# A change to a kernel

A Trainium2 kernel in Tile. Each change is traced through the code before it is run; then its result is given, and at the end why.

## The inputs

From the reference program:

~~~python
kernel_name = 'mk_conv_preact_d4_conv_nchw128_3cdb8c'
~~~

The reference program's inputs, by name, type and shape:

~~~text
x: float32 [2, 128, 56, 56]
L0_conv_w_qkv: float32 [384, 128]
L0_conv_w_proj: float32 [128, 128]
L0_conv_b_proj: float32 [128]
L0_conv_ln_g: float32 [128]
L0_conv_ln_b: float32 [128]
L1_conv_weight: float32 [128, 128, 3, 3]
L1_conv_bias: float32 [128]
L2_conv_router_w: float32 [512, 8]
L2_conv_w1: float32 [8, 512, 2048]
L2_conv_w2: float32 [8, 1024, 512]
L3_conv_f_in_w: float32 [512, 128]
L3_conv_f_conv_w: float32 [256, 4]
L3_conv_f_conv_b: float32 [256]
L3_conv_f_xproj_w: float32 [40, 256]
L3_conv_f_dt_w: float32 [256, 8]
L3_conv_f_dt_b: float32 [256]
L3_conv_f_Alog: float32 [256, 16]
L3_conv_f_D: float32 [256]
L3_conv_f_out_w: float32 [128, 256]
L3_conv_b_in_w: float32 [512, 128]
L3_conv_b_conv_w: float32 [256, 4]
L3_conv_b_conv_b: float32 [256]
L3_conv_b_xproj_w: float32 [40, 256]
L3_conv_b_dt_w: float32 [256, 8]
L3_conv_b_dt_b: float32 [256]
L3_conv_b_Alog: float32 [256, 16]
L3_conv_b_D: float32 [256]
L3_conv_b_out_w: float32 [128, 256]
L3_conv_fuse_w: float32 [128, 256]
L3_conv_ln_w: float32 [128]
L3_conv_ln_b: float32 [128]
~~~

## The kernel

This version passes the check below. Parts that the changes do not touch are left out, as marked.

~~~python
from contextlib import ExitStack
import concourse.bass as bass
import concourse.tile as tile
from concourse import mybir
from concourse.masks import make_identity
from concourse._compat import with_exitstack
F32 = mybir.dt.float32
AF = mybir.ActivationFunctionType
ALU = mybir.AluOpType
AX = mybir.AxisListType
PSUM = bass.MemoryType.PSUM
EXP_LN = "natural_log_exp_and_others"
P = 128
NB = 2
# ... lines 15 to 17 left out
NBLK = N // BLK
# ... lines 19 to 116 left out
def agent_attention(net, wide=None, conv=None):
# ... lines 118 to 120 left out
    tiles = [(m, min(P, N - m)) for m in range(0, N, P)]
    with ExitStack() as ctx:
        one = ctx.enter_context(tc.tile_pool(name="l0_one", bufs=1))
        kq = ctx.enter_context(tc.tile_pool(name="l0_kq", bufs=3))
        work = ctx.enter_context(tc.tile_pool(name="l0_work", bufs=2))
# ... lines 126 to 334 left out
def short_attention(net, wide, conv):
# ... lines 336 to 339 left out
    tiles = [(m, min(P, N - m)) for m in range(0, N, P)]
    STEPS = len(tiles)
    SUM = 5
    with ExitStack() as ctx:
        one = ctx.enter_context(tc.tile_pool(name="l0_one", bufs=1))
        work = ctx.enter_context(tc.tile_pool(name="l0_work", bufs=2))
# ... lines 346 to 350 left out
            def tile(self, shape, dtype, name, tag):
                return bank(name)
# ... lines 353 to 368 left out
        ends = one.tile([P, 2, NB, NBLK], F32, name="ends")
        asum = one.tile([T, NB, NBLK, 4 * heads], F32, name="asum")
        conv.load(one.tile([P, N], F32, name="cw", tag="k1")[:, : 9 * P], banks)
# ... lines 372 to 437 left out
        class Block:
# ... lines 439 to 528 left out
            def divide(self):
# ... lines 530 to 532 left out
                nc.vector.tensor_reduce(ends[:, 0, self.m.b, self.k : self.k + 1], rec, AX.X, ALU.max)
                nc.vector.tensor_reduce(ends[:, 1, self.m.b, self.k : self.k + 1], rec, AX.X, ALU.min)
# ... lines 535 to 595 left out
        after = {
            4: "divide",
            6: "project",
            8: "measure",
            10: "normalize",
            13: "turn_back",
# ... lines 602 to 606 left out
        with tc.manual_schedule(engines={E.PE, E.Activation, E.DVE}):
# ... lines 608 to 663 left out
            for n, (v, op, cmp, limit) in enumerate(
                (
                    (ends[:, 0].rearrange("p b k -> p (b k)"), ALU.max, ALU.is_gt, 1e20),
                    (ends[:, 1].rearrange("p b k -> p (b k)"), ALU.min, ALU.is_lt, 1e-30),
                    (aflat, ALU.max, ALU.is_gt, 1e30),
                    (aflat, ALU.min, ALU.is_lt, 1e-20),
                )
            ):
                size = v.shape[0]
                nc.vector.tensor_reduce(worst[:size, n : n + 1], v, AX.X, op)
                nc.vector.tensor_single_scalar(bad[:size, n : n + 1], worst[:size, n : n + 1], limit, cmp)
            total = net.small.tile([P, 1], F32, name="bad_sum", tag="bad_sum")
            nc.vector.tensor_reduce(total, bad, AX.X, ALU.add)
            w_ps = bank("w_ps")
            nc.tensor.matmul(w_ps[0:1, 0:1], full[:, 0:1], total, start=True, stop=True)
            nc.vector.tensor_single_scalar(wide, w_ps[0:1, 0:1], 0.5, ALU.is_gt)
    return [0]
PAD = HW + 2
class Conv3x3:
    def __init__(self, net, keep):
        self.net = net
        self.wt = keep.tile([P, 9, P], F32, name="cwt")
        self.bias = net.column("L1_conv_bias")
        self.norms = {}
    def load(self, raw, ps):
        net = self.net
        w = raw.rearrange("f (c k) -> f c k", k=9)
        net.nc.gpsimd.dma_start(w, net.a["L1_conv_weight"].rearrange("f c i j -> f c (i j)"))
        for k in range(9):
            net.transposed(self.wt[:, k, :], w[:, :, k], ps, "mm")
    def norm(self, b, ps, tag):
        self.norms[b] = self.net.group_norm(b, ps, tag)
    def pad(self, b, pad, k):
        nc = self.net.nc
        p3 = pad.rearrange("c (h w) -> c h w", w=PAD)
        r0 = 1 + k * ROWS
        edges = [p3[:, r0 : r0 + ROWS, 0], p3[:, r0 : r0 + ROWS, PAD - 1]]
        if k == 0:
            edges.append(p3[:, 0, :])
        if k == NBLK - 1:
            edges.append(p3[:, PAD - 1, :])
        for edge in edges:
            nc.gpsimd.memset(edge, 0.0)
        self.net.normed(
            p3[:, r0 : r0 + ROWS, 1 : PAD - 1],
            self.net.xb(b, k).rearrange("c (h w) -> c h w", w=HW),
            self.norms[b],
        )
    def block(self, b, k, pad, acc):
        net, nc = self.net, self.net.nc
        p3 = pad.rearrange("c (h w) -> c h w", w=PAD)
        for n in range(9):
            i, j = divmod(n, 3)
            nc.tensor.matmul(
                acc[:, :BLK].rearrange("f (r w) -> f r w", w=HW),
                self.wt[:, n, :],
                p3[:, k * ROWS + i : k * ROWS + i + ROWS, j : j + HW],
                start=n == 0,
                stop=n == 8,
            )
        nc.vector.scalar_tensor_tensor(net.xb(b, k), acc[:, :BLK], self.bias, net.xb(b, k), ALU.add, ALU.add)
        net.take_stats(b, k)
SLOTS = 128
TILES = 32
class PatchExperts:
    def __init__(self, net, keep):
        self.net, self.keep = net, keep
        self.experts, self.hidden = 8, 1024
        self.half = HW // 2
        self.tok = self.half * self.half
        self.toks = NB * self.tok
        self.nt = self.toks // T
    def place(self, b, q):
        v = self.net.x[:, b, :].rearrange("c (h p w r) -> c p r h w", p=2, r=2, w=self.half)
        return v[:, q // 2, q % 2]
    def route(self, dram, wpool):
        net, nc, a = self.net, self.net.nc, self.net.a
        tc = net.tc
        experts, half, tok, toks, nt = self.experts, self.half, self.tok, self.toks, self.nt
        I32 = mybir.dt.int32
        keep = self.keep
        self.xd = dram.tile([toks, 512], F32, name="xd")
        self.os = dram.tile([TILES * SLOTS, 512], F32, name="os")
        with tc.tile_pool(name="l2_route", bufs=1) as one, tc.tile_pool(
            name="l2_route_ps", bufs=2, space=PSUM
        ) as ps:
            rw = one.tile([P, 4, experts], F32, name="rw")
            nc.gpsimd.dma_start(rw, a["L2_conv_router_w"].rearrange("(c q) e -> c q e", q=4))
            shape = [T, nt, experts]
            def wide(v):
                return v.unsqueeze(2).to_broadcast(shape)
            rank = one.tile([T, experts], F32, name="rank")
            for e in range(experts):
                nc.gpsimd.memset(rank[:, e : e + 1], float(experts - e))
            rank3 = rank.unsqueeze(1).to_broadcast(shape)
            before = one.tile([T, T], F32, name="before")
            nc.gpsimd.memset(before, 1.0)
            nc.gpsimd.affine_select(
                out=before, in_=before, compare_op=ALU.is_gt, fill=0.0, base=0, pattern=[[1, T]], channel_multiplier=-1
            )
            every = one.tile([T, P], F32, name="every")
            nc.gpsimd.memset(every, 1.0)
            step = one.tile([P, experts, nt], F32, name="step")
            nc.gpsimd.memset(step, 1.0)
            nc.gpsimd.memset(step[:, :, 0:1], 0.0)
            def count(name, n, by=1, down=0, parts=P):
                t = one.tile([parts, n], F32, name=name)
                nc.gpsimd.iota(
                    t, pattern=[[by, n]], base=0, channel_multiplier=down, allow_small_or_imprecise_dtypes=True
                )
                return t
            count_to = count("count_to", TILES)
            slot_of = count("slot_of", SLOTS, parts=T)
            token = count("token", nt, by=T, down=1, parts=T)
            most = -(-toks // SLOTS)
            floor = one.tile([P, most], F32, name="floor")
            nc.gpsimd.tensor_scalar(floor, count_to[:, :most], float(SLOTS), 0.0, ALU.mult, ALU.add)
            xq = wpool.tile([P, 4, 2 * self.hidden], F32, name="xq", tag="w1")
            lg = one.tile(shape, F32, name="lg")
            for b in range(NB):
                mr = net.group_norm(b, ps, "tr")
                for q in range(4):
                    net.normed(
                        xq[:, q, b * tok : (b + 1) * tok].rearrange("c (h w) -> c h w", w=half), self.place(b, q), mr
                    )
                l_ps = ps.tile([P, 512], F32, name="l_ps", tag="tr")
                some = range(b * nt // NB, (b + 1) * nt // NB)
                for n, t in enumerate(some):
                    for q in range(4):
                        nc.tensor.matmul(
                            l_ps[:T, n * experts : (n + 1) * experts],
                            xq[:, q, t * T : (t + 1) * T],
                            rw[:, q, :],
                            start=q == 0,
                            stop=q == 3,
                        )
                nc.vector.tensor_copy(
                    lg[:, some[0] : some[-1] + 1, :],
                    l_ps[:T, : len(some) * experts].rearrange("t (n e) -> t n e", e=experts),
                )
                for t in some:
                    tp = ps.tile([P, 512], F32, name="xt_ps", tag="tr")
                    for q in range(4):
                        nc.tensor.transpose(tp[:T, q * P : (q + 1) * P], xq[:, q, t * T : (t + 1) * T], net.ident)
                    xt = one.tile([T, 512], F32, name="xt", tag="xt", bufs=4)
                    nc.scalar.copy(xt, tp[:T, :])
                    nc.sync.dma_start(self.xd[t * T : (t + 1) * T, :], xt)
            pr = one.tile(shape, F32, name="pr")
            red = one.tile([T, nt], F32, name="red")
            nc.vector.tensor_reduce(red, lg, AX.X, ALU.max)
            nc.vector.tensor_tensor(pr, lg, wide(red), ALU.subtract)
            nc.scalar.activation(pr, pr, AF.Exp)
            sm = one.tile([T, nt], F32, name="sm")
            nc.vector.tensor_reduce(sm, pr, AX.X, ALU.add)
            nc.vector.reciprocal(sm, sm)
            nc.vector.tensor_tensor(pr, pr, wide(sm), ALU.mult)
            tops, hots = [], []
            for n in range(2):
                top = one.tile([T, nt], F32, name=f"top{n}")
                nc.vector.tensor_reduce(top, pr, AX.X, ALU.max)
                hot = one.tile(shape, F32, name=f"hot{n}")
                nc.vector.tensor_tensor(hot, pr, wide(top), ALU.is_equal)
                nc.vector.tensor_tensor(hot, hot, rank3, ALU.mult)
                lead = one.tile([T, nt], F32, name=f"lead{n}")
                nc.vector.tensor_reduce(lead, hot, AX.X, ALU.max)
                nc.vector.tensor_tensor(hot, hot, wide(lead), ALU.is_equal)
                if n == 0:
                    nc.vector.scalar_tensor_tensor(
                        pr.rearrange("t n e -> t (n e)"),
                        hot.rearrange("t n e -> t (n e)"),
                        -2.0,
                        pr.rearrange("t n e -> t (n e)"),
                        ALU.mult,
                        ALU.add,
                    )
                tops.append(top)
                hots.append(hot)
            both = one.tile(shape, F32, name="both")
            nc.vector.tensor_add(both, hots[0], hots[1])
            flat = both.rearrange("t n e -> t (n e)")
            tot = ps.tile([P, 512], F32, name="tot", tag="tr")
            nc.tensor.matmul(tot[:, : nt * experts], every, flat, start=True, stop=True)
            pre = ps.tile([P, 512], F32, name="pre", tag="tr")
            nc.tensor.matmul(pre[:T, : nt * experts], before, flat, start=True, stop=True)
            by_e = one.tile([P, experts, nt], F32, name="by_e")
            nc.vector.tensor_copy(by_e, tot[:, : nt * experts].rearrange("p (n e) -> p e n", e=experts))
            upto = one.tile([P, experts, nt], F32, name="upto")
            nc.vector.tensor_tensor_scan(
                upto.rearrange("p e n -> p (e n)"),
                step.rearrange("p e n -> p (e n)"),
                by_e.rearrange("p e n -> p (e n)"),
                0.0,
                ALU.mult,
                ALU.add,
            )
            over = one.tile([P, experts, most], F32, name="over")
            nc.vector.tensor_tensor(
                over,
                upto[:, :, nt - 1 : nt].to_broadcast([P, experts, most]),
                floor.unsqueeze(1).to_broadcast([P, experts, most]),
                ALU.is_gt,
            )
            tiles = one.tile([P, experts], F32, name="tiles")
# ... lines 867 to 872 stand in the diff
                ends.unsqueeze(1).to_broadcast([P, TILES, experts]),
                count_to.unsqueeze(2).to_broadcast([P, TILES, experts]),
                ALU.is_le,
            )
            whose = one.tile([P, TILES], F32, name="whose")
            nc.vector.tensor_reduce(whose, past, AX.X, ALU.add)
            self.whose = keep.tile([P, TILES], I32, name="whose_i")
            nc.vector.tensor_scalar_min(self.whose, whose, float(experts - 1))
            nc.vector.tensor_sub(upto, upto, by_e)
            start = one.tile([P, experts], F32, name="start")
            nc.vector.tensor_sub(start, ends, tiles)
            nc.vector.tensor_scalar_mul(start, start, float(SLOTS))
            slot = one.tile(shape, F32, name="slot")
            nc.vector.tensor_tensor(
                slot,
                pre[:T, : nt * experts].rearrange("t (n e) -> t n e", e=experts),
                upto[:T].rearrange("p e n -> p n e"),
                ALU.add,
            )
            nc.vector.tensor_tensor(slot, slot, start[:T].unsqueeze(1).to_broadcast(shape), ALU.add)
            total = one.tile([T, nt], F32, name="total")
            nc.vector.tensor_add(total, tops[0], tops[1])
            nc.vector.reciprocal(total, total)
            self.slots = []
            inv = ps.tile([P, 512], F32, name="inv", tag="tr")
            room = wpool.tile([P, self.hidden // P, 512], F32, name="room", tag="w2").rearrange("p j d -> p (j d)")
            is_slot = room[:T, : nt * SLOTS].rearrange("t (n s) -> t n s", s=SLOTS)
            what = room[:T, nt * SLOTS : nt * (SLOTS + 2 * TILES)].rearrange("t (n h j) -> t n h j", h=2, j=TILES)
            for n in range(2):
                nc.vector.tensor_tensor(hots[n], hots[n], slot, ALU.mult)
                at = one.tile([T, nt], F32, name=f"at{n}")
                nc.vector.tensor_reduce(at, hots[n], AX.X, ALU.add)
                at_i = keep.tile([T, nt], I32, name=f"at_i{n}")
                nc.vector.tensor_copy(at_i, at)
                self.slots.append(at_i)
                nc.vector.tensor_mul(tops[n], tops[n], total)
                tile_i = one.tile([T, nt], I32, name=f"tile_i{n}")
                nc.vector.tensor_single_scalar(tile_i, at_i, 7, ALU.logical_shift_right)
                tile_f = one.tile([T, nt], F32, name=f"tile_f{n}")
                nc.vector.tensor_copy(tile_f, tile_i)
                low = one.tile([T, nt], F32, name=f"low{n}")
                nc.vector.scalar_tensor_tensor(low, tile_f, -float(SLOTS), at, ALU.mult, ALU.add)
                nc.vector.tensor_tensor(
                    is_slot,
                    slot_of.unsqueeze(1).to_broadcast([T, nt, SLOTS]),
                    low.unsqueeze(2).to_broadcast([T, nt, SLOTS]),
                    ALU.is_equal,
                )
                by_tile = [T, nt, TILES]
                nc.vector.tensor_tensor(
                    what[:, :, 0, :],
                    count_to[:T].unsqueeze(1).to_broadcast(by_tile),
                    tile_f.unsqueeze(2).to_broadcast(by_tile),
                    ALU.is_equal,
                )
                nc.vector.tensor_tensor(
                    what[:, :, 1, :], what[:, :, 0, :], tops[n].unsqueeze(2).to_broadcast(by_tile), ALU.mult
                )
                nc.vector.tensor_tensor(
                    what[:, :, 0, :], what[:, :, 0, :], token.unsqueeze(2).to_broadcast(by_tile), ALU.mult
                )
                for t in range(nt):
                    nc.tensor.matmul(
                        inv[:, : 2 * TILES],
                        is_slot[:, t, :],
                        what[:, t].rearrange("t h j -> t (h j)"),
                        start=n == 0 and t == 0,
                        stop=n == 1 and t == nt - 1,
                    )
            self.whom = keep.tile([P, TILES], I32, name="whom")
            nc.vector.tensor_copy(self.whom, inv[:, :TILES])
            self.share = keep.tile([P, TILES], F32, name="share")
            nc.vector.tensor_copy(self.share, inv[:, TILES : 2 * TILES])
    def rows_of(self, out, table, at, limit):
        self.net.nc.gpsimd.indirect_dma_start(
            out=out,
            out_offset=None,
            in_=table,
            in_offset=bass.IndirectOffsetOnAxis(ap=at, axis=0),
            bounds_check=limit - 1,
            oob_is_err=False,
        )
    def run(self, wpool, work, ps):
        net, nc, a = self.net, self.net.nc, self.net.a
        experts, hidden, toks = self.experts, self.hidden, self.toks
        nj = hidden // P
        w1s = a["L2_conv_w1"].rearrange("e (c q) f -> e c q f", q=4)
        w2s = a["L2_conv_w2"].rearrange("e (j k) d -> e k j d", k=P)
        def weights(j):
            e = nc.sync.value_load(self.whose[0:1, j : j + 1], min_val=0, max_val=experts - 1)
            w1 = wpool.tile([P, 4, 2 * hidden], F32, name="w1", tag="w1")
            nc.sync.dma_start(w1, w1s[bass.ds(e, 1)].rearrange("o c q f -> (o c) q f"))
# ... lines 965 to 973 stand in the diff
            xc = work.tile([P, 4, SLOTS], F32, name="xs_c", tag="xs_c")
            nc.vector.tensor_copy(xc.rearrange("c q s -> c (q s)"), tp)
            he = work.tile([SLOTS, hidden], F32, name="he", tag="he")
            for c in range(2):
                parts = []
                for part in (1, 0):
                    h_ps = ps.tile([P, 512], F32, name="h_ps", tag="h", bufs=4)
                    f0 = part * hidden + c * 512
                    for q in range(4):
                        nc.tensor.matmul(h_ps, xc[:, q, :], w1[:, q, f0 : f0 + 512], start=q == 0, stop=q == 3)
                    parts.append(h_ps)
                sg = work.tile([SLOTS, 512], F32, name="sg", tag="sg")
                nc.scalar.activation(sg, parts[0], AF.Sigmoid)
                nc.vector.tensor_mul(he[:, c * 512 : (c + 1) * 512], parts[1], sg)
            return he
        def down(j, he, w2):
            ht = work.tile([P, nj, SLOTS], F32, name="ht", tag="ht")
            for c in range(2):
                tp = ps.tile([P, 512], F32, name="he_ps", tag="tr")
                for i in range(4):
                    f0 = (4 * c + i) * P
                    nc.tensor.transpose(tp[:, i * P : (i + 1) * P], he[:, f0 : f0 + P], net.ident)
                to = ht[:, 4 * c : 4 * c + 4, :].rearrange("k j s -> k (j s)")
                if c == 0:
                    nc.scalar.copy(to, tp)
                else:
                    nc.vector.tensor_copy(to, tp)
            o_ps = ps.tile([P, 512], F32, name="o_ps", tag="o")
            for i in range(nj):
                nc.tensor.matmul(o_ps, ht[:, i, :], w2[:, i, :], start=i == 0, stop=i == nj - 1)
# ... lines 1004 to 1017 stand in the diff
        for k in range(self.nt // NB):
            t = b * self.nt // NB + k
            gs = []
            for n in range(2):
                g = gathered(f"g{n}")
                self.rows_of(g, self.os, self.slots[n][:, t : t + 1], TILES * SLOTS)
                gs.append(g)
            nc.vector.tensor_add(gs[0], gs[0], gs[1])
            tp = bank("y_ps")
            for q in range(4):
                nc.tensor.transpose(
                    tp[:, q * T : (q + 1) * T], gs[0].rearrange("t (c q) -> t q c", q=4)[:, q, :], net.ident[:T, :T]
                )
            r0 = k * (T // half)
            for q in range(4):
                xv = self.place(b, q)[:, r0 : r0 + T // half, :]
                nc.vector.tensor_tensor(
                    xv, xv, tp[:, q * T : (q + 1) * T].rearrange("c (h w) -> c h w", w=half), ALU.add
                )
            net.take_stats(b, k)
def every_e(net, pool, n):
    t = pool.tile([P, n], F32, name="ones_e")
    net.nc.gpsimd.memset(t, 1.0)
    return t
MAMBA_STATES, MAMBA_RANK, MAMBA_TAPS = 16, 8, 4
POOLED = {"f": (1, 4, 6), "b": (1, 4)}
class MambaWeights:
    def __init__(self, net, one, nat, bank):
        nc, a = net.nc, net.a
        S, R, K = MAMBA_STATES, MAMBA_RANK, MAMBA_TAPS
        PAIRS = S // 2
        H = P // 2
        LOW = R + 2 * S
        class Banks:
            def tile(self, shape, dtype, name, tag):
                return bank(name)
        ps = Banks()
        class Way:
            pass
        ways = self.ways = []
        fw = nat.tile([P, 2, P], F32, name="fw")
        nc.scalar.dma_start(fw, a["L3_conv_fuse_w"].rearrange("o (m c) -> o m c", m=2))
        for n, d in enumerate("fb"):
            def of(name, d=d):
                return a[f"L3_conv_{d}_{name}"]
            w = Way()
            w.d = d
            w.pooled = POOLED[d]
            win = nat.tile([P, 4, P], F32, name=f"{d}_in", tag="nat_in")
            nc.scalar.dma_start(win, of("in_w").rearrange("(m o) c -> o m c", o=P))
            taps = nat.tile([P, 2, K], F32, name=f"{d}_conv", tag="nat_conv")
            nc.scalar.dma_start(taps, of("conv_w").rearrange("(m p) k -> p m k", p=P))
            w.conv = one.tile([P, 2, K, P], F32, name=f"{d}_conv_t")
            w.gate = one.tile([P, 2, P], F32, name=f"{d}_gate_t")
            for m in range(2):
                scaled = nat.tile([P, K, P], F32, name=f"{d}_scaled", tag="nat_scaled")
                for k in range(K):
                    nc.vector.tensor_scalar_mul(scaled[:, k, :], win[:, m, :], taps[:, m, k : k + 1])
                    net.transposed(w.conv[:, m, k, :], scaled[:, k, :], ps, "mm")
                net.transposed(w.gate[:, m, :], win[:, 2 + m, :], ps, "mm")
            xp = nat.tile([LOW, 2, P], F32, name=f"{d}_xp", tag="nat_xp")
            nc.scalar.dma_start(xp, of("xproj_w").rearrange("o (m c) -> o m c", m=2))
            w.xp_t = one.tile([P, 2, LOW], F32, name=f"{d}_xp_t")
            dw = nat.tile([P, 2, R], F32, name=f"{d}_dw", tag="nat_dw")
            nc.scalar.dma_start(dw, of("dt_w").rearrange("(m p) r -> p m r", p=P))
            w.dt_t = one.tile([R, 2, P], F32, name=f"{d}_dt_t")
            ow = nat.tile([P, 2, P], F32, name=f"{d}_ow", tag="nat_ow")
            nc.scalar.dma_start(ow, of("out_w").rearrange("o (m c) -> o m c", m=2))
            w.out_t = one.tile([P, 2, P], F32, name=f"{d}_out_t")
            ft = nat.tile([P, P], F32, name=f"{d}_ft", tag="nat_ft")
            net.transposed(ft, fw[:, n, :], ps, "mm")
            for m in range(2):
                net.transposed(w.xp_t[:, m, :], xp[:, m, :], ps, "mm")
                net.transposed(w.dt_t[:, m, :], dw[:, m, :], ps, "mm")
                o_ps = ps.tile([P, 512], F32, name="fo_ps", tag="mm")
                nc.tensor.matmul(o_ps[:, :P], ow[:, m, :], ft, start=True, stop=True)
                nc.vector.tensor_copy(w.out_t[:, m, :], o_ps[:, :P])
            w.A = one.tile([P, PAIRS, 4], F32, name=f"{d}_A")
            for s in range(2):
                src = of("Alog").rearrange("(q c) (j s) -> s c j q", c=H, s=2)
# ... lines 1098 to 1122 left out
def mamba_pair(net, out, wts, combine):
# ... lines 1124 to 1138 left out
    with ExitStack() as ctx:
        work = ctx.enter_context(tc.tile_pool(name="l3_work", bufs=2))
        dram = ctx.enter_context(tc.tile_pool(name="l3_dram", bufs=3, space=bass.MemoryType.DRAM))
# ... lines 1142 to 1390 left out
        for n, blk in enumerate(blocks):
# ... lines 1392 to 1413 left out
            else:
                before = blocks[n - 1]
# ... lines 1416 to 1419 left out
                book(at + 14, lambda blk=blk, before=before: silu(blk, before))
# ... lines 1421 to 1442 left out
        fetches, waiting = [], []
# ... lines 1444 to 1494 left out
def layers(tc, a, out, wide, attention):
    with ExitStack() as ctx:
        net = Net(ctx, tc, a)
        keep = ctx.enter_context(tc.tile_pool(name="keep2", bufs=1, side="right"))
        with tc.tile_pool(name="l1_keep", bufs=1) as taps:
            conv = Conv3x3(net, taps)
            done = attention(net, wide, conv)
            dram = ctx.enter_context(tc.tile_pool(name="l2_dram", bufs=1, space=bass.MemoryType.DRAM))
            experts = PatchExperts(net, keep)
            one = ctx.enter_context(tc.tile_pool(name="l3_one", bufs=1, side="right"))
            with tc.tile_pool(name="l2_w", bufs=2) as wpool:
                with tc.tile_pool(name="l1_ps", bufs=2, space=PSUM) as ps, tc.tile_pool(name="l1", bufs=2) as nat:
                    if 0 not in done:
                        conv.load(nat.tile([P, 9 * P], F32, name="cw"), ps)
                    for b in range(NB):
                        if b not in done:
                            pad = wpool.tile([P, 4, 2048], F32, name=f"pad{b}", tag="w1").rearrange("p q f -> p (q f)")
# ... lines 1512 to 1517 left out
                    experts.route(dram, wpool)
                    wts = MambaWeights(net, one, nat, lambda name: ps.tile([P, 512], F32, name=name, tag="mm"))
                with tc.tile_pool(name="l2_work", bufs=2, reuse_waits="tile") as work, tc.tile_pool(
                    name="l2_ps", bufs=2, space=PSUM
                ) as ps:
                    experts.run(wpool, work, ps)
        mamba_pair(net, out, wts, experts.combine)
@with_exitstack
def network(ctx: ExitStack, tc: tile.TileContext, a: dict, out: bass.AP):
    keep = ctx.enter_context(tc.tile_pool(name="keep", bufs=1))
    wide = keep.tile([1, 1], mybir.dt.int32, name="wide")
    layers(tc, a, out, wide, short_attention)
    with tc.If(tc.nc.values_load(wide[0:1, 0:1], min_val=0, max_val=1) > 0):
# ... lines 1531 to 1551 left out
~~~

## The check

Each version is built for the chip and then run in the instruction-level simulator with its race detector on. The run must end, and the outputs must be finite and agree with the reference within bounds. A version can fail by a data race, a semaphore race, a deadlock, NaN or inf, wrong values, a read of memory that it has not written, or a refusal by the build. The simulator fills memory that was never written with NaN and refuses most reads of bytes that still belong to an earlier tile. Tile gives a tile its slot at its first write; tiles of one tag take their slots in the order in which the code first writes them, while other ready work may be reordered; a deadlock over slots is found when the kernel is built. The race detector takes semaphore waits and drains, with what follows from them, as order. Queue order serves between TensorE's matmuls and transposes, except in the row-tile case below; on another engine it does not order a compute instruction's write after an earlier compute instruction's read, whatever the distance. It also counts as data races, when nothing orders them, two engines on one PSUM bank and 32-partition quadrant, reads included; two matmuls from different row tiles of one tiling mode into one bank and quadrant; and two Pool instructions in which different Q7 cores both read or both write the same 16 partitions, the cores being counted from each operand's start partition. A wait on an engine's compute instruction covers its earlier compute instructions. Most reads of SBUF or PSUM bytes last written under another tensor's name are refused, padding included.

## Change 1, to the kernel above

~~~diff
--- before.py
+++ after.py
@@ -867,6 +867,10 @@
             nc.vector.tensor_reduce(tiles, over, AX.X, ALU.add)
             ends = one.tile([P, experts], F32, name="ends")
             nc.vector.tensor_tensor_scan(ends, every_e(net, one, experts), tiles, 0.0, ALU.mult, ALU.add)
+            self.fewest = -(-toks // SLOTS)
+            more = keep.tile([1, 1], I32, name="more")
+            nc.vector.tensor_scalar_add(more, ends[0:1, experts - 1 : experts], -float(self.fewest))
+            self.more = more
             past = one.tile([P, TILES, experts], F32, name="past")
             nc.vector.tensor_tensor(
                 past,
@@ -965,9 +969,11 @@
             w2 = wpool.tile([P, nj, 512], F32, name="w2", tag="w2")
             nc.sync.dma_start(w2, w2s[bass.ds(e, 1)].rearrange("o k j d -> (o k) j d"))
             return w1, w2
-        def up(j, w1):
+        def gather(j):
             xr = work.tile([SLOTS, 512], F32, name="xr", tag="xr", bufs=4)
             self.rows_of(xr, self.xd, self.whom[:, j : j + 1], toks)
+            return xr
+        def up(j, w1, xr):
             tp = ps.tile([P, 512], F32, name="xr_ps", tag="tr")
             for q in range(4):
                 nc.tensor.transpose(tp[:, q * P : (q + 1) * P], xr[:, q * P : (q + 1) * P], net.ident)
@@ -1004,14 +1010,25 @@
             ot = work.tile([SLOTS, 512], F32, name="ot", tag="ot")
             nc.scalar.mul(ot, o_ps, self.share[:, j : j + 1])
             nc.scalar.dma_start(self.os[j * SLOTS : (j + 1) * SLOTS, :], ot)
+        more = nc.values_load(self.more[0:1, 0:1], min_val=0, max_val=TILES - self.fewest)
         last = None
-        for j in range(TILES):
+        for j in range(self.fewest):
             w1, w2 = weights(j)
-            he = up(j, w1)
+            he = up(j, w1, gather(j))
             if last is not None:
                 down(*last)
             last = (j, he, w2)
-        down(*last)
+        w1, w2 = weights(self.fewest)
+        xrs = {j: gather(j) for j in range(self.fewest, self.fewest + 3)}
+        first, before = (w1, w2), last
+        for n in net.tc.Switch(more, TILES - self.fewest + 1):
+            last = before
+            for j in range(self.fewest, self.fewest + n):
+                w1, w2 = first if j == self.fewest else weights(j)
+                he = up(j, w1, xrs[j] if j in xrs else gather(j))
+                down(*last)
+                last = (j, he, w2)
+            down(*last)
     def combine(self, b, gathered, bank):
         net, nc = self.net, self.net.nc
         half = self.half
~~~

### Trace

**Step 1. The hunks.**
- Hunk 1 (route): sets `self.fewest = -(-toks // SLOTS)`. It adds `more`, a [1,1] int32 tile in `keep`, written by VectorE from `ends[0:1, 7:8]`.
- Hunk 2 (run): the indirect gather into `xr` (tag "xr", 4 slots) moves from `up` to `gather(j)`. `up` now takes `xr` as an argument.
- Hunk 3 (run): a `values_load` of `more` is added. The static loop shrinks to `self.fewest` trips. `weights(self.fewest)` and three gathers are issued ahead. Then a `Switch` of `TILES - self.fewest + 1` cases runs the other trips, touching tags w1, w2, xr, xs_c, he, sg, ht, ot, tr, h and o, as well as DRAM `os`.

**Step 2. Sizes.** The constants N, T, BLK and HW are in lines left out. The printed bounds fit HW = 56: half = 28, tok = 784, toks = 1568, T = 112 and nt = 14. As a check, `room` holds 4096 elements per partition, and 14·(128 + 64) = 2688 fits. Top-2 gives 3136 assignments over 8 experts. Total tiles are at least ceil(3136/128) = 25 and at most floor((3136 + 8·127)/128) = 32, which equals `TILES`. So `fewest` = 13, equal to `most`, and the Switch has 32 − 13 + 1 = 20 cases. These numbers are inferred. The slot argument below only needs at least three cases.

**Step 3. Is 13 wrong as a count of fewest tiles?** The true minimum is 25, so 13 is a loose lower bound. `more` = ends[7] − 13 lies in 12..19, inside `min_val=0, max_val=19`. The static trips cover 0..12 and the case covers 13..13+n−1, so the tiles run are exactly the used ones. Skipped tiles have no slot pointing at them: `slot` comes from `start`, the rank before and `upto`, all below `ends[7]·SLOTS`. `combine` gathers only those rows of `os`. The values are right.

**Step 4. Is the write of `more` legal, and is it read after it is written?** The scan writes `ends` three lines above it. The input is fp32 in SBUF at partition 0 and the output is int32 in SBUF, the same form as `tensor_scalar_min(self.whose, whose, ...)`, which writes int32 from fp32. The counts are small integers, exact in VectorE's fp32. `keep` is "keep2", which outlives `route`, so the bytes are still there at `values_load`. Tile generates the semaphore for that read. `network` already uses the same call form on `wide`. No fault here.

**Step 5. `gather` split from `up`.** `whom` is written at the end of `route`, before `run`. In the static loop `up(j, w1, gather(j))` evaluates the gather first, so xr is written before the transposes that read it. Order and slots are unchanged there.

**Step 6. Tag "xr" around the Switch, 4 slots.** `xrs` holds 13, 14 and 15. They are first written before the Switch and read inside its cases. Suppose all three stay held through the Switch. One slot is left: gather(16) takes it, up(16) reads it, and gather(17) waits for that. This works, only serially.

**Step 7. Tag "w1", 2 slots.** Before the Switch, w1(12) is done once up(12) has run, and w1(13) is `first`. Every case with n ≥ 1 reads w1(13). w1(14) in a case takes w1(12)'s slot. w1(15) comes after up(14) and can reuse w1(14)'s slot even while w1(13) stays held. No cycle.

**Step 8. Tag "w2", 2 slots: is one left for a case?** Static trip 12 allocates w2(12), then runs up(12) and down(11), then sets `last = (12, he, w2)`. The old `down(*last)` after the loop is removed, so w2(12) has no reader before the Switch. `before = last` carries it in. `w1, w2 = weights(self.fewest)` writes w2(13), which takes w2(11)'s slot, free after down(11). At Switch entry both slots are taken by tiles with readers still to come: w2(12) through `before` in all 20 cases, w2(13) through `first` in cases 1 to 19.

**Step 9. Walking cases 0 to 2.**
- Case 0 runs down(12) only and needs no new w2.
- Case 1: j = 13 uses `first`, then up(13), down(12), and after the loop down(13). No new w2.
- Case 2: j = 13 as above. Then j = 14 calls `weights(14)`, whose DMA first-writes a w2 tile and so needs a slot. Within this case down(12) has read w2(12) for the last time. But case 3 and later also contain down(12) on the same tile object, traced afterwards.

A tile's release depends on all its accessors, and w2(12)'s accessors extend to case 19. The release cannot come before the later cases' instructions, while a conditional block is scheduled as a discrete unit, not interleaved with what lies outside it. So w2(14) in case 2 waits for a release behind case 2. w2(13) is no help: its reader down(13) comes in trip 14 after `weights(14)`, and it too has readers in later cases. Neither slot can be freed, so the slots form a cycle, found at build.

**Step 10. Could releases be made per case?** If the Switch let each case release an outer tile after that case's own last use, w2(14) would take w2(12)'s slot and the build would go through. The code of `Switch` is not printed, so this stays open. The dependence of a release on all accessors speaks against it.

**Step 11. Tag "he", 2 slots.** he(12) is likewise carried in through `before`. In case 2, he(13) takes the other slot and he(14) is written in up(14), before down(13) in code order. With he(12) held, he(14) needs he(13) released by down(13). That work writes other tags (ht, tr, o, ot) and may be reordered ahead, since up(14)'s own tr tile is done by then. This alone need not deadlock, but it is tight.

**Step 12. Remaining places.** PSUM tag "h" has 4 slots, all local to a case; "o" and "tr" have 2, also local. Writes of `os` rows are disjoint per j. `whose[0:1, j]` is within 0..31. SBUF growth is one [1,1] tile. The 190 trips inside the cases lengthen the program but break no printed rule.

**Step 13. Weighing.** Values, bounds and operand rules close. The fault met first is the missing third slot for tag w2 from case 2 on, at build time and independent of the data. Its one uncertainty is how the Switch treats tiles allocated outside it. The forecast is a slot deadlock. If it should pass, w2(12) read by down(12) in every case is the riskiest access, and only a per-case release would close it.

Verdict before the run: it deadlocks (chance of passing: 27 in 100).

### Result

The version deadlocked.

~~~text
DeadlockException: Deadlock detected!
Tile w2_8742 (needed by I-8743, InstDMACopy from kernel.py::970) is waiting for a slot of tag 'w2' (without tag= or offset=, a tile's tag is its name) of pool 'l2_w' (bufs=2); all of that tag's slots are held by w2_8472, w2_8548.
If the tiles on a line above must be live at the same time, raise bufs= for their tag or give some of them another tag.
  line 1565, in kernel: with _tile.TileContext(nc) as tc:
~~~

## Trying a fix

Step 9 found it: w2_8742, which I-8743 on line 970 fills, is w2(14) of case 2, and the holders w2_8472 and w2_8548 are w2(12) and w2(13). The repair frees one slot before the Switch and recycles it inside each case.

~~~diff
--- before.py
+++ after.py
@@ -1021,13 +1021,11 @@
         w1, w2 = weights(self.fewest)
         xrs = {j: gather(j) for j in range(self.fewest, self.fewest + 3)}
-        first, before = (w1, w2), last
+        first = (w1, w2)
+        down(*last)
         for n in net.tc.Switch(more, TILES - self.fewest + 1):
-            last = before
             for j in range(self.fewest, self.fewest + n):
                 w1, w2 = first if j == self.fewest else weights(j)
                 he = up(j, w1, xrs[j] if j in xrs else gather(j))
-                down(*last)
-                last = (j, he, w2)
-            down(*last)
+                down(j, he, w2)
     def combine(self, b, gathered, bank):
         net, nc = self.net, self.net.nc
~~~

With down(12) ahead of the Switch, only w2(13) stays held across the cases. Each later w2 takes the other slot, and its down precedes the next weights call; w1 likewise keeps one slot, xr one of four, and he both. No space is added. The risks are case 0, now empty, and a fault behind the deadlock, such as the handling of rows of os that no trip writes. Chance of passing: 77 in 100.

The patched version passed the check.

The pass confirms that moving `down(*last)` ahead of the Switch and calling `down(j, he, w2)` in each trip clears the deadlock; the patched version was not run on a chip. The patch cures the fault for the check. It gives up the order of `up(j)` before the previous `down` inside the cases. Freeing a slot before the Switch is not the only way out that the message offers: it also names a higher `bufs=` or another tag, which no run tried. By step 3's range the empty case 0 was not taken.

## Why change 1 failed

The deciding rule is that a tile's slot is released only after all its accessors. Tile tracks those accessors, and it schedules a conditional block as a discrete unit, so a tile from outside that several cases read keeps its slot at least until the last of those cases. For w2(12) and w2(13) that is the last case of the Switch.

Before the change no conditional block stood in `run`: each w2 tile had one `down`, traced once, and its slot came free after it.

On a chip. The build stops while the instructions are being ordered, so no program exists and nothing reaches a chip.

The trace in hindsight. The forecast was right. Steps 8 and 9 decided it, and they hold. Recounted: 3136/128 gives at least 25 tiles, 4152/128 at most 32, `fewest` 13, 20 cases and 190 inner trips.

Step 2's sizes rest on left-out constants. Step 10 left the Switch's release rule as a guess; the deadlock speaks for the rule that step 9 used, since both w2 slots stayed held. Step 11's tight `he` tag is gone from the patched version, where he(12) is read before the Switch and both slots serve the case. Step 3 closed the unwritten `os` rows on values alone; the patched version does not fill them either, and the check did not refuse it.

To carry over. When a change loads tiles before a Switch and reads them in several cases, count the slots of each tag that those tiles keep until the Switch ends. Then check that every case can still rotate its own tiles through the slots left over.
